# A change to a kernel

A Trainium2 kernel in raw Bass. Each change is traced through the code before it is run; then its result is given, and at the end why.

## The inputs

The reference program's inputs, by name, type and shape:

~~~text
L0_attn_x: float32 [2, 2048, 128]
L0_attn_w_q: float32 [128, 1024]
L0_attn_w_k: float32 [128, 1024]
L0_attn_w_v: float32 [128, 2048]
L0_attn_w_a: float32 [128, 16]
L0_attn_w_b: float32 [128, 16]
L0_attn_w_g: float32 [128, 2048]
L0_attn_w_out: float32 [2048, 128]
L0_attn_A_log: float32 [16]
L0_attn_dt_bias: float32 [16]
L0_attn_conv_q: float32 [1024, 4]
L0_attn_conv_k: float32 [1024, 4]
L0_attn_conv_v: float32 [2048, 4]
L0_attn_norm_w: float32 [128]
L0_ffn_wqkv: float32 [2, 128, 1536]
L0_ffn_q_scale: float32 [2, 64]
L0_ffn_k_scale: float32 [2, 64]
L0_ffn_wo: float32 [2, 512, 128]
L0_ffn_ln_g: float32 [2, 128]
L0_ffn_ln_b: float32 [2, 128]
L0_ffn_w1: float32 [2, 128, 682]
L0_ffn_b1: float32 [2, 682]
L0_ffn_w2: float32 [2, 341, 128]
L0_ffn_b2: float32 [2, 128]
L1_attn_time_maa_x: float32 [128]
L1_attn_time_maa: float32 [4, 1, 1, 128]
L1_attn_maa_w1: float32 [128, 128]
L1_attn_maa_w2: float32 [4, 32, 128]
L1_attn_decay_w1: float32 [64, 128]
L1_attn_decay_w2: float32 [64, 128]
L1_attn_aaa_w1: float32 [16, 128]
L1_attn_aaa_w2: float32 [16, 128]
L1_attn_kkk_w1: float32 [16, 128]
L1_attn_kkk_w2: float32 [16, 128]
L1_attn_gate_w1: float32 [128, 128]
L1_attn_gate_w2: float32 [128, 128]
L1_attn_ma_w1: float32 [16, 128]
L1_attn_ma_w2: float32 [16, 128]
L1_attn_mk_w1: float32 [16, 128]
L1_attn_mk_w2: float32 [16, 128]
L1_attn_time_decay: float32 [128]
L1_attn_time_faaaa: float32 [128]
L1_attn_time_aaaaa: float32 [128]
L1_attn_time_misc_a: float32 [128]
L1_attn_time_misc_k: float32 [128]
L1_attn_Wr: float32 [128, 128]
L1_attn_Wk: float32 [128, 128]
L1_attn_Wv: float32 [128, 128]
L1_attn_Wo: float32 [128, 128]
L1_attn_ln_w: float32 [128]
L1_attn_ln_b: float32 [128]
L1_ffn_wqkv: float32 [2, 128, 1536]
L1_ffn_q_scale: float32 [2, 64]
L1_ffn_k_scale: float32 [2, 64]
L1_ffn_wo: float32 [2, 512, 128]
L1_ffn_ln_g: float32 [2, 128]
L1_ffn_ln_b: float32 [2, 128]
L1_ffn_w1: float32 [2, 128, 682]
L1_ffn_b1: float32 [2, 682]
L1_ffn_w2: float32 [2, 341, 128]
L1_ffn_b2: float32 [2, 128]
~~~

## The kernel

This version passes the check below. Parts that the changes do not touch are left out, as marked.

~~~python
from contextlib import ExitStack, contextmanager
import numpy as np
import concourse.bass as bass
from concourse import mybir
F32 = mybir.dt.float32
ALU = mybir.AluOpType
ACT = mybir.ActivationFunctionType
AX_X = mybir.AxisListType.X
P = 128
B, T, D = 2, 2048, 128
NC = T // P
HALF = P // 2
# ... lines 13 to 32 left out
        cols = np.array([c for c in i if (c // s) % 2 == 0])
# ... lines 34 to 39 left out
    def __init__(self, sem, per, primed=False):
        self.sem, self.per, self.primed = sem, per, primed
    def prime(self, eng):
        assert self.primed
        eng.sem_inc(self.sem, self.per)
    def now(self, turn, k=None):
        k = self.per - 1 if k is None else k
        return self.sem, turn * self.per + (self.per * self.primed + k + 1)
    def before(self, turn, k=None):
# ... lines 49 to 67 left out
        self.eng, self.sem, self.per, self.k, self.turn = eng, sem, per, 0, 0
# ... lines 69 to 84 left out
        ps = ctx.enter_context(nc.psum_tensor("ps_xT", [P, 8, 4, P], F32))
# ... lines 86 to 110 left out
def gated_delta(nc, A, cst, xT, x1T, sems):
    names = ["w_q", "w_k", "w_v", "w_a", "w_b", "w_g", "w_out", "A_log", "dt_bias", "conv_q", "conv_k", "conv_v", "norm_w"]
    W = {n: A["L0_attn_" + n] for n in names}
    with ExitStack() as ctx:
        def sb(name, shape):
            return ctx.enter_context(nc.sbuf_tensor("gd_" + name, shape, F32))
# ... lines 117 to 123 left out
        S = sb("S", [P, H // 2, DV])
        mhalf = sb("mhalf", [P, 2 * H])
        ps = [ctx.enter_context(nc.psum_tensor(f"gd_ps{i}", [P, 512], F32)) for i in range(8)]
# ... lines 127 to 170 left out
        qk = sb("qk", [P, 2 * H, DK])
        v = sb("v", [P, H, DV])
        gate = sb("gate", [P, H, DV])
        qT = sb("qT", [P, H // 2, P])
        kT = sb("kT", [P, H // 2, P])
# ... lines 176 to 179 left out
        X = sb("X", [P, H, P])
# ... lines 181 to 193 left out
        Tm, o, R = gV, decay, v
        PT, yT, y, squares = scratch, X, delta, X
# ... lines 196 to 202 left out
        def sig(name, per, primed=False):
            return Signal(sems("gd_" + name), per, primed)
# ... lines 205 to 211 left out
        t_mm, t_out = sig("qk_turned", 4), sig("qkT", 4)
# ... lines 213 to 233 left out
        SLICE = [2, 3, 0, 1, 4, 5, 6, 7]
# ... lines 235 to 238 left out
        def half(gi):
            return slice(64 * (gi % 2), 64 * (gi % 2) + 64)
# ... lines 241 to 251 left out
        with nc.Block() as block:
# ... lines 253 to 270 left out
            def _(pe):
                w = lambda pair_: pe.wait_ge(*pair_)
                ident = cst[:, C_IDENT:C_IDENT + P]
                def project(n, i):
                    if 2 <= i < 4 or i >= 6:
                        w(proj_out.now(n, i - 2))
                    elif i >= 4:
                        w(t_out.now(n, i - 2))
                    for t in range(TAPS if i < 8 else 1):
                        ins = pe.matmul(ps[4 + i % 2][:], xwin[:, t:t + P] if i < 8 else xwin[:, PAD:PAD + P],
                                        taps[:, t, 512 * SLICE[i]:512 * (SLICE[i] + 1)] if i < 8 else w_g[:, 512 * (i - 8):512 * (i - 7)],
                                        start=(t == 0), stop=(t == TAPS - 1 or i >= 8))
                    ins.then_inc(proj_mm.sem, 1)
# ... lines 284 to 288 left out
                def mid(n):
# ... lines 290 to 295 left out
                    for part, normed in ((1, kn_s), (0, qn_s)):
# ... lines 297 to 304 left out
                        for g0 in range(0, G, 2):
                            w(t_out.now(n, 2 * (1 - part) + g0 // 2))
                            w(exp_s.now(n, g0 + 1) if part else nA_s.now(n, g0 + 1))
                            for k in range(HG):
                                for gi in (g0, g0 + 1):
                                    at = pair(HG * gi + k)
# ... lines 311 to 317 left out
                def late(n, b):
# ... lines 319 to 321 left out
                    for g0 in range(0, G, 2):
                        w(PT_s.now(n, g0 + 1)); w(S_s.before(n, g0 + 1))
                        for k in range(HG):
                            for gi in (g0, g0 + 1):
                                at = pair(HG * gi + k)
# ... lines 327 to 329 left out
                    for g0 in range(0, G, 2):
# ... lines 331 to 334 left out
                        for k in range(HG):
                            for gi in (g0, g0 + 1):
                                at = pair(HG * gi + k)
# ... lines 338 to 409 left out
            def _(act):
                yT_s.prime(act)
                w = lambda pair_: act.wait_ge(*pair_)
                def project(n, i):
                    w(proj_mm.now(n, i))
                    src = ps[4 + i % 2][:]
                    if i < 4:
                        dst = qk[:, 8 * SLICE[i]:8 * (SLICE[i] + 1)].rearrange("p (k two) x -> p two k x", two=2)
                        src = src.rearrange("p (two k x) -> p two k x", two=2, k=4)
                    else:
                        dst = (v[:, 4 * (i - 4):4 * (i - 3)] if i < 8 else gate[:, 4 * (i - 8):4 * (i - 7)]).rearrange("p h x -> p (h x)")
                    act.activation(dst, src, ACT.Silu).then_inc(proj_out.sem, 1)
# ... lines 422 to 426 left out
                def mid(n):
# ... lines 428 to 432 left out
                    for q in range(4):
                        w(t_mm.now(n, q))
                        dst = (kT if q < 2 else qT)[:, 4 * (q % 2):4 * (q % 2) + 4]
# ... lines 436 to 477 left out
            def _(dve):
# ... lines 479 to 488 left out
                def decays(n):
                    w(e_ab_s.now(n))
                    a, t0, t1, t2, t3 = e_ab[:, 0:H], *(t[:] for t in tmp[:4])
# ... lines 492 to 508 left out
                def norms(n):
                    cn.start(n)
                    for i, first in enumerate((H, 0)):
                        w(sq_s.now(n, i))
                        part = slice(first, first + H)
                        cn.link(dve.tensor_reduce(sq_sum[:, part], scratch[:].rearrange("p h (two x) -> p (h two) x", two=2)[:, part], AX_X, ALU.add))
                        if first:
                            dve.tensor_scalar(sq_sum[:, part], sq_sum[:, part], 1e-6, None, ALU.add).then_inc(ss_s.sem, 1)
                        else:
                            dve.tensor_scalar(sq_sum[:, part], sq_sum[:, part], 1e-6, float(DK), ALU.add, ALU.mult).then_inc(ss_s.sem, 1)
                    cn.end()
                    for i, (first, done) in enumerate(((H, kn_s), (0, qn_s))):
                        w(rn_s.now(n, i))
                        part = slice(first, first + H)
                        dve.tensor_tensor(qk[:, part], qk[:, part], r_norm[:, part].unsqueeze(2).to_broadcast([P, H, DK]), ALU.mult).then_inc(done.sem, 1)
# ... lines 524 to 552 left out
                def late(n):
# ... lines 554 to 560 left out
                    for l, s in enumerate(LEVELS):
                        for gi in range(G):
                            w(z_mm.now(n, G * l + gi))
                            mask = cst[:, C_MERGE + 64 * l:C_MERGE + 64 * (l + 1)].unsqueeze(1).to_broadcast([P, HG, 64])
# ... lines 565 to 620 left out
            def _(pool):
# ... lines 622 to 624 left out
                def early(n):
# ... lines 626 to 630 left out
                    for gi in range(G):
                        pool.tensor_tensor(heads(gV, gi), heads(g, gi).unsqueeze(2).to_broadcast([P, HG, P]),
                                           cst[:, C_UPTO:C_UPTO + P].unsqueeze(1).to_broadcast([P, HG, P]), ALU.mult).then_inc(gV_s.sem, 1)
                    for i, first in enumerate((H, 0)):
                        w(ss_s.now(n, i))
                        pool.tensor_tensor(r_norm[:, first:first + H], sq_sum[:, first:first + H], mhalf[:, 0:H], ALU.pow).then_inc(rn_s.sem, 1)
                def mid(n):
                    for gi in range(G):
                        w(exp_s.now(n, gi))
                        pool.tensor_tensor(heads(decay, gi), heads(decay, gi),
                                           cst[:, C_UPTO:C_UPTO + P].unsqueeze(1).to_broadcast([P, HG, P]), ALU.mult).then_inc(dec_s.sem, 1)
                    pool.memset(Tm[:], 0.0).then_inc(Tm_zero.sem, 1)
                def late(n):
                    w(t_mm.now(n)); w(dec_s.now(n))
                    for gi in range(G):
                        pool.tensor_tensor(k_dec(gi), of_group(gi, 1),
                                           heads(decay, gi)[:, :, P - 1:P].to_broadcast([P, HG, DK]), ALU.mult).then_inc(kd_s.sem, 1)
                    w(proj_out.now(n))
                    pool.tensor_tensor(gate[:], gate[:], norm_w[:].unsqueeze(1).to_broadcast([P, H, DV]), ALU.mult).then_inc(gate_s.sem, 1)
                def root(n):
                    for i in range(2):
                        w(oss_s.now(n, i))
                        part = slice(H // 2 * i, H // 2 * (i + 1))
                        pool.tensor_tensor(o_rn[:, part], tmp[4][:, part], mhalf[:, part], ALU.pow).then_inc(orn_s.sem, 1)
# ... lines 655 to 667 left out
AH, AD, WIN = 8, 64, 64
INNER = AH * AD
KEYS = WIN + P
# ... lines 671 to 674 left out
def rope_table():
    f = np.float32
    half = np.arange(0, AD, 2, dtype=f)
    inv = f(1.0) / np.power(f(10000.0), half / f(AD)).astype(f)
    t = np.arange(T, dtype=f)
    fr = (t[:, None] * inv[None, :]).astype(f)
    fr = np.concatenate([fr, fr], -1)
    base = (half + f(0.4 * AD)) / f(1.4 * AD)
    power = (t - f(T // 2)) / f(32.0)
    sc = np.power(base[None, :].astype(np.float64), power[:, None].astype(np.float64))
    sc = np.concatenate([sc, sc], -1)
    cos, sin = np.cos(fr.astype(np.float64)), np.sin(fr.astype(np.float64))
    sin = sin * np.where(np.arange(AD) < AD // 2, -1.0, 1.0)
    return np.stack([cos * sc * 8, sin * sc * 8, cos / sc, sin / sc], 1).astype(f)
def mask_table():
    p = np.arange(P)[:, None]
    i, j = p % WIN, np.arange(P)[None, :] - WIN
    seen = (j <= i) & (j >= i - WIN)
    return np.where(np.stack([seen & ((j >= 0) | (p >= WIN)), seen], 1), 0.0, NEG).astype(np.float32)
class LocalAttention:
    def __init__(self, nc, sems):
        def sig(name, per, primed=False):
# ... lines 697 to 711 stand in the diff
            return Signal(sems("ff_" + name), per, primed)
        self.f_loaded = sems("ff_loaded")
        self.f_h = sigf("h", 2)
        self.f_mean, self.f_xc, self.f_sq, self.f_var = sigf("mean_mm", 2), sigf("centred", 2), sigf("squares", 2), sigf("var_mm", 2)
        self.f_sd, self.f_rs, self.f_spread = sigf("variance", 2), sigf("rstd", 2), sigf("rstd_spread", 2)
        self.f_n, self.f_hn = sigf("scaled", 2), sigf("h_norm", 2)
        self.f_g_mm, self.f_a_mm, self.f_gelu, self.f_h2 = sigf("g_mm", 6), sigf("a_mm", 6, True), sigf("gelu", 6), sigf("hidden", 6)
        self.f_out, self.f_xo = sigf("out_mm", 2), sigf("x_out", 2, True)
        self.f_const = sems("ff_constants")
    def prime(self, nc):
# ... lines 722 to 735 stand in the diff
                self.f_xo.prime(dve)
def ffn_block(nc, A, cst, pre, xo, xa, sems):
    la = LocalAttention(nc, sems)
    la.prime(nc)
    W = {n: A[pre + n] for n in ("wqkv", "q_scale", "k_scale", "wo", "ln_g", "ln_b", "w1", "b1", "w2", "b2")}
    with ExitStack() as ctx:
        def sb(name, shape):
            return ctx.enter_context(nc.sbuf_tensor(pre + "sb_" + name, shape, F32))
        masks = sb("masks", [P, NC, P])
        rope = sb("rope", [P, NC, 4, AD])
        scales = sb("scales", [P, 4, AD])
        wqkv = sb("wqkv", [P, 3 * INNER])
        wo = sb("wo", [P, INNER // P, D])
        w1 = sb("w1", [P, 2 * HID])
        w2 = sb("w2", [P, 3, D])
        vecs = sb("vecs", [P, 9])
        ps = [ctx.enter_context(nc.psum_tensor(f"{pre}ps{i}", [P, 512], F32)) for i in range(8)]
        L = [ps[0:4], ps[4:8]]
        with nc.Block() as block:
# ... lines 755 to 758 left out
            def _(pool):
                pool.wait_ge(la.f_const, 16)
                pool.tensor_copy(masks[:, 2:NC], masks[:, 1:2].to_broadcast([P, NC - 2, P]))
        with nc.Fori(0, DEPTH) as layer:
            one = bass.ds(layer, 1)
            with nc.Block() as block:
                @block.sync
                def _(sp):
                    sp.dma_start(rope[:].rearrange("p c f d -> p c (f d)"), A["rope"].rearrange("(c p) f d -> p c (f d)", p=P)).then_inc(la.loaded, 16)
                    for i, n in enumerate(("q_scale", "k_scale")):
# ... lines 769 to 772 left out
                    sp.dma_start(wqkv[:], W["wqkv"][one].rearrange("o p n -> p (o n)")).then_inc(la.f_loaded, 16)
                    sp.dma_start(wo[:], W["wo"][one].rearrange("o (c p) n -> p (o c) n", p=P)).then_inc(la.f_loaded, 16)
# ... lines 775 to 779 left out
                    for i in range(2):
                        for k, (lo, hi) in enumerate(HID_CUTS):
                            sp.dma_start(vecs[0:hi - lo, 3 + 3 * i + k:4 + 3 * i + k],
                                         W["b1"][one, HID * i + lo:HID * i + hi].rearrange("o p -> p o")).then_inc(la.f_loaded, 16)
# ... lines 784 to 787 left out
                def _(dve):
                    dve.wait_ge(la.loaded, (layer + 1) * (16 * 7))
                    dve.tensor_tensor(rope[:], rope[:], scales[:].unsqueeze(1).to_broadcast([P, NC, 4, AD]), ALU.mult)
            attention_layer(nc, cst, xo, xa, la, masks, rope, wqkv, wo, ps, layer * NC, pre)
            feed_forward(nc, cst, xa, xo, la, w1, w2, vecs, L, layer * (T // FW), pre)
class TileSignal:
    def __init__(self, sem, per, primed=False):
        self.sem, self.per, self.ahead = sem, per, 2 * per * primed
    def prime(self, eng):
        assert self.ahead
        eng.sem_inc(self.sem, self.ahead)
    def now(self, tile, k=None):
        k = self.per - 1 if k is None else k
        return self.sem, tile * self.per + (self.ahead + k + 1)
    def ago(self, tile, back, k=None):
        assert self.ahead
        k = self.per - 1 if k is None else k
        return self.sem, tile * self.per + (self.ahead - back * self.per + k + 1)
def attention_layer(nc, cst, xin, xout, la, masks, rope, wqkv, wo, ps, turn0, pre):
    with ExitStack() as ctx:
        def sb(name, shape):
            return [ctx.enter_context(nc.sbuf_tensor(f"{pre}{name}{i}", shape, F32)) for i in range(2)]
        hT = sb("hT", [P, P])
        sq = sb("sq", [P, 2 * INNER])
        t1, t2 = sb("t1", [P, 2 * INNER]), sb("t2", [P, 2 * INNER])
        v, vs = sb("v", [P, AH, AD + 1]), sb("vs", [P, AH, AD + 1])
        ss, r = sb("ss", [P, 2 * AH]), sb("r", [P, 2 * AH])
        qT, kT = sb("qT", [P, AH // 2, P]), sb("kT", [P, AH // 2, KEYS])
        s, pT = sb("s", [P, 2, AH // 2, P]), sb("pT", [P, 2, AH // 2, P])
        mx, nb, rs = sb("mx", [P, 2, AH // 2]), sb("nb", [P, 2, AH // 2]), sb("rs", [P, 2, AH // 2])
# ... lines 818 to 827 stand in the diff
                dve.memset(mhalf[:], -0.5)
                for b in range(2):
                    dve.memset(v[b][:, :, AD:AD + 1], 1.0)
                    dve.memset(vs[b][:, :, AD:AD + 1], 1.0)
                    dve.memset(vs[b][0:WIN, :, 0:AD], 0.0)
                    dve.memset(kT[b][:, :, 0:WIN], 0.0)
        with nc.Block() as block:
# ... lines 835 to 967 stand in the diff
                        for k in range(4):
                            h = 2 * k + i
# ... lines 970 to 1048 stand in the diff
                        dve.reciprocal(rs[b][:, i], gathered(i)[:, :, AD]).then_inc(la.inv.sem, 1)
                    for i in range(2):
# ... lines 1051 to 1079 stand in the diff
        def sb(name, shape):
            return [ctx.enter_context(nc.sbuf_tensor(f"{pre}f_{name}{i}", shape, F32)) for i in range(2)]
        h, sq = sb("h", [P, FW]), sb("sq", [P, FW])
        var, rstd = sb("var", [P, FW // P]), sb("rstd", [P, FW // P])
        gl, h2 = sb("gl", [P, 3, FW]), sb("h2", [P, 3, FW])
        mhalf = sb("mhalf", [P, FW // P])[0]
        ones, ident = cst[:, C_ONES:C_ONES + P], cst[:, C_IDENT:C_IDENT + P]
        at = lambda b, c, shift=0: bass.ds(c * FW + (b * (PAD + T) + PAD - shift), FW)
        with nc.Block() as block:
            @block.vector
            def _(dve):
                dve.memset(mhalf[:], -0.5)
        with nc.Block() as block:
            @block.gpsimd
            def _(pool):
                w = lambda x: pool.wait_ge(*x)
                with pool.Fori(0, T // FW) as c:
                    n = turn0 + c
                    for b in range(2):
                        w(la.f_sd.now(n, b))
                        pool.tensor_tensor(rstd[b][:], var[b][:], mhalf[:], ALU.pow).then_inc(la.f_rs.sem, 1)
            @block.tensor
            def _(pe):
                w = lambda x: pe.wait_ge(*x)
                with pe.Fori(0, T // FW) as c:
# ... lines 1105 to 1108 left out
                    for b in range(2):
                        w(la.f_sq.now(n, b))
                        for j in range(FW // P):
                            ins = pe.matmul(L[b][1][:, j:j + 1], sq[b][:, P * j:P * (j + 1)], ones[:, 0:1], start=True, stop=True)
# ... lines 1113 to 1133 left out
            def _(act):
                w = lambda x: act.wait_ge(*x)
                with act.Fori(0, T // FW) as c:
                    n = turn0 + c
                    for b in range(2):
                        w(la.f_a_mm.before(n, 3 * b + 2))
                        act.activation(h[b][0:64], xin[0:64, at(b, c)], ACT.Copy)
                        act.activation(h[b][64:128], xin[64:128, at(b, c, 1)], ACT.Copy).then_inc(la.f_h.sem, 1)
# ... lines 1142 to 1173 left out
def post_norm(nc, cst, terms, dst, sems, tag):
    with ExitStack() as ctx:
        def sb(name, shape):
            return [ctx.enter_context(nc.sbuf_tensor(f"{tag}{name}{i}", shape, F32)) for i in range(2)]
        x, sq = sb("x", [P, FW]), sb("sq", [P, FW])
        var, rstd = sb("var", [P, FW // P]), sb("rstd", [P, FW // P])
        mhalf = sb("mhalf", [P, FW // P])[0]
        ps = [[ctx.enter_context(nc.psum_tensor(f"{tag}ps{b}{i}", [P, 512], F32)) for i in range(2)] for b in range(2)]
        ones, ident = cst[:, C_ONES:C_ONES + P], cst[:, C_IDENT:C_IDENT + P]
        at = lambda b, c: bass.ds(c * FW + (b * (PAD + T) + PAD), FW)
        sig = lambda name, primed=False: Signal(sems(tag + name), 2, primed)
        summed, mean, centred, squares = sig("summed"), sig("mean_mm"), sig("centred"), sig("squares")
# ... lines 1186 to 1239 left out
RH, RS = 16, 8
# ... lines 1241 to 1244 left out
CB = T // CS
BLK = 16
# ... lines 1247 to 1258 left out
def wkv_mixer(nc, A, cst, xin, xout, spare):
# ... lines 1260 to 1262 left out
    with ExitStack() as ctx:
        def sb(name, shape):
            return ctx.enter_context(nc.sbuf_tensor("wkv_" + name, shape, F32))
# ... lines 1266 to 1280 left out
def wkv_factors(nc, W, cst, xin, xp, fA, fB, fK, vT, gT, bon, cum, WoT, lnv, sems):
    MAA, R_, K_, V_, GATE, HW, HK, O_ = range(8)
    FT = FW // CB
    with ExitStack() as ctx:
        def sb(name, shape):
            return ctx.enter_context(nc.sbuf_tensor("wf_" + name, shape, F32))
# ... lines 1287 to 1294 left out
        ps = [ctx.enter_context(nc.psum_tensor(f"wf_ps{i}", [P, 512], F32)) for i in range(8)]
        L = [ps[0:4], ps[4:8]]
        ident = cst[:, C_IDENT:C_IDENT + P]
# ... lines 1298 to 1352 left out
        sq = [xm[i][:, 3] for i in range(2)]
        ex, eq, eb, ea = ut, [t[:] for t in hw], [t[:] for t in hk], [t[:] for t in xx]
        def sig(name, per=2, primed=False):
            return Signal(sems("wf_" + name), per, primed)
# ... lines 1357 to 1549 left out
def wkv_steps(nc, A, cst, xp, fA, fB, fK, vT, cum, S, sems):
    with ExitStack() as ctx:
        def sb(name, shape):
            return ctx.enter_context(nc.sbuf_tensor("ws_" + name, shape, F32))
# ... lines 1554 to 1561 left out
        ps_v = [ctx.enter_context(nc.psum_tensor(f"ws_ps_v{i}", [P, RS // 2, B, CB], F32)) for i in range(2)]
# ... lines 1563 to 1566 left out
        v_mm, vk_s = sems("ws_v_mm"), sems("ws_update_v")
        two = lambda t: t.rearrange("p (b n) -> p b n", b=B)
        v4, k4, a4, b4 = (two(t[:, 0:B * T]) for t in (vT, fK, fA, fB))
        at = lambda t: slice(CB * t, CB * (t + 1))
        rows = lambda t, b, n, s: t[:, b, at(s)].unsqueeze(1).to_broadcast([P, n, CB])
# ... lines 1572 to 1670 left out
        ident = cst[:, C_IDENT:C_IDENT + P]
        headsum = cst[:, C_HEADS:C_HEADS + P]
        head = cst[:, C_HEAD:C_HEAD + RH]
        ps_s = [ctx.enter_context(nc.psum_tensor(f"wo_ps_s{i}", [P, 512], F32)) for i in range(2)]
# ... lines 1675 to 1677 left out
        zero, m_s, t_mm, ev_s = (sems("wo_" + n) for n in ("zero", "M_spread", "M_turned", "MT"))
# ... lines 1679 to 1713 left out
                def residual(k, b):
                    dve.wait_ge(o_mm, nth(k, b) + 1)
                    dve.tensor_tensor(xout[:, tok(k, b)], ps_m[b][:], xin[:, tok(k, b)], ALU.add).then_inc(out_s, 1)
# ... lines 1717 to 1774 left out
                def project(k, b):
                    pe.wait_ge(g_s, nth(k, b) + 1)
                    pe.matmul(ps_m[b][:], WoT[:], y[b][:], start=True, stop=True).then_inc(o_mm, 1)
# ... lines 1778 to 1813 left out
                def squares(k, b):
                    act.wait_ge(cen_s, nth(k, b) + 1)
                    act.activation(ysq[b][:], y[b][:], ACT.Square).then_inc(sq_s, 1)
# ... lines 1817 to 1865 left out
        ps = ctx.enter_context(nc.psum_tensor("out_ps", [P, 8, 4, P], F32))
# ... lines 1867 to 1923 left out
    arrays.update(constants=constant_table(), rope=rope_table(), masks=mask_table(), wkv_constants=wkv_table())
# ... lines 1925 to 1930 left out
~~~

## The check

Each version is built for the chip and then run in the instruction-level simulator with its race detector on. The run must end, and the outputs must be finite and agree with the reference within bounds. A version can fail by a data race, a semaphore race, a deadlock, NaN or inf, wrong values, a read of memory that it has not written, or a refusal by the build. The simulator fills memory that was never written with NaN and refuses most reads of bytes that still belong to an earlier tile.

## Change 1, to the kernel above

~~~diff
--- before.py
+++ after.py
@@ -697,15 +697,17 @@
             return TileSignal(sems("la_" + name), per, primed)
         self.loaded = sems("la_loaded")
         self.h = sig("h", 1)
-        self.qkv_mm = sig("qkv_mm", 3, True)
-        self.sq, self.v, self.rope = sig("squares", 2), sig("v", 1), sig("rope", 2)
-        self.ssum, self.ss, self.r = sig("sum_of_squares", 2), sig("ss", 2), sig("inv_norm", 2)
-        self.ksum, self.qk = sig("keys_added", 1), sig("qk", 2)
-        self.t_mm, self.qkT = sig("qk_turned", 2), sig("qkT", 2)
+        self.k_mm, self.q_mm, self.v_mm = sig("k_mm", 1), sig("q_mm", 1), sig("v_mm", 1, True)
+        self.rot_k, self.rot_q = sig("k_rotated", 1), sig("q_rotated", 1)
+        self.sq_k, self.sq_q, self.sum_k, self.sum_q = sig("k_squares", 1), sig("q_squares", 1), sig("k_square_sums", 1), sig("q_square_sums", 1)
+        self.ss_k, self.ss_q, self.r_k, self.r_q = sig("k_ss", 1), sig("q_ss", 1), sig("k_inv_norm", 1), sig("q_inv_norm", 1)
+        self.k_sum, self.q_sum, self.k_normed = sig("k_added", 1), sig("q_added", 1), sig("k_normed", 1)
+        self.tk_mm, self.tq_mm = sig("k_turned", 1), sig("q_turned", 1)
+        self.kT, self.qT, self.v = sig("kT", 1, True), sig("qT", 1, True), sig("v", 2, True)
         self.sim_mm, self.masked, self.top = sig("sim_mm", 2), sig("masked", 2, True), sig("max", 2)
-        self.nb, self.kh, self.p = sig("neg_max", 2), sig("k_halo", 1, True), sig("p", 2)
+        self.nb, self.kh, self.p = sig("neg_max", 2), sig("k_halo", 1, True), sig("p", 2, True)
         self.pt_mm, self.pT = sig("p_turned", 2), sig("pT", 2)
-        self.av_mm, self.vh, self.inv = sig("av_mm", 1), sig("v_halo", 1, True), sig("inv_sums", 2)
+        self.av_mm, self.vh, self.inv = sig("av_mm", 2), sig("v_halo", 1, True), sig("inv_sums", 2)
         self.o, self.ot_mm, self.oT = sig("o", 2, True), sig("o_turned", 1), sig("oT", 1)
         self.out_mm, self.xo = sig("out_mm", 1), sig("x_out", 1, True)
         def sigf(name, per, primed=False):
@@ -722,14 +724,18 @@
         with nc.Block() as block:
             @block.tensor
             def _(pe):
-                self.qkv_mm.prime(pe)
+                self.v_mm.prime(pe)
                 self.f_a_mm.prime(pe)
             @block.scalar
             def _(act):
-                self.vh.prime(act)
+                self.kT.prime(act)
+                self.qT.prime(act)
+                self.v.prime(act)
+                self.p.prime(act)
             @block.vector
             def _(dve):
                 self.kh.prime(dve)
+                self.vh.prime(dve)
                 self.o.prime(dve)
                 self.masked.prime(dve)
                 self.xo.prime(dve)
@@ -818,10 +824,24 @@
         o, oT = sb("o", [P, AH // 2, 2, AD]), sb("oT", [P, INNER // P, P])
         mhalf = ctx.enter_context(nc.sbuf_tensor(pre + "mhalf", [P, AH], F32))
         ident = cst[:, C_IDENT:C_IDENT + P]
+        Q, K = slice(0, INNER), slice(INNER, 2 * INNER)
+        ps_k, ps_q, ps_v, ps_o = ps[0], ps[1], ps[2], ps[7]
+        ps_s, ps_p = ps[3:5], ps[5:7]
         half = lambda i: slice(64 * i, 64 * i + 64)
         at = lambda b, c, shift=0: bass.ds(c * P + (b * (PAD + T) + PAD - shift), P)
         tile = lambda b, c: turn0 * 2 + (2 * c + b)
-        gathered = lambda i: ps[6 + i][:, 0:4 * (AD + 1)].rearrange("p (k x) -> p k x", k=4)
+        gathered = lambda i: ps_p[i][:, 0:4 * (AD + 1)].rearrange("p (k x) -> p k x", k=4)
+        by_head = lambda x: x.rearrange("p (h d) -> p h d", h=AH)
+        ahead = lambda b, c, n: ((b + n) % 2, c + (b + n) // 2)
+        outside = lambda c: isinstance(c, int) and not 0 <= c < NC
+        def pipeline(eng, step):
+            for t in range(-3, 0):
+                step(t % 2, t // 2)
+            with eng.Fori(0, NC - 2) as c:
+                step(0, c)
+                step(1, c)
+            for t in range(2 * NC - 4, 2 * NC):
+                step(t % 2, t // 2)
         with nc.Block() as block:
             @block.vector
             def _(dve):
@@ -835,133 +855,162 @@
             @block.gpsimd
             def _(pool):
                 w = lambda x: pool.wait_ge(*x)
-                def project(b, c):
+                def normed(b, c):
+                    if outside(c):
+                        return
                     t = tile(b, c)
-                    w(la.rope.now(t, 0))
-                    ks = t1[b][:, INNER:2 * INNER]
-                    pool.tensor_tensor(ks, ks, t2[b][:, INNER:2 * INNER], ALU.add).then_inc(la.ksum.sem, 1)
-                    w(la.rope.now(t, 1))
-                    pool.tensor_tensor(t1[b][:, 0:INNER], t1[b][:, 0:INNER], t2[b][:, 0:INNER], ALU.add).then_inc(la.qk.sem, 1)
-                    w(la.ss.now(t, 0))
                     rk, rq = r[b][:, AH:2 * AH], r[b][:, 0:AH]
-                    pool.tensor_tensor(rk, ss[b][:, AH:2 * AH], mhalf[:, 0:AH], ALU.pow).then_inc(la.r.sem, 1)
-                    w(la.ksum.now(t)); w(la.r.now(t, 0))
-                    k3 = ks.rearrange("p (h d) -> p h d", h=AH)
-                    pool.tensor_tensor(k3, k3, rk.unsqueeze(2).to_broadcast([P, AH, AD]), ALU.mult).then_inc(la.qk.sem, 1)
-                    w(la.ss.now(t, 1))
-                    pool.tensor_tensor(rq, ss[b][:, 0:AH], mhalf[:, 0:AH], ALU.pow).then_inc(la.r.sem, 1)
-                project(0, 0)
-                project(1, 0)
-                with pool.Fori(0, NC - 1) as c:
-                    project(0, c + 1)
-                    project(1, c + 1)
+                    w(la.rot_k.now(t))
+                    pool.tensor_tensor(t1[b][:, K], t1[b][:, K], t2[b][:, K], ALU.add).then_inc(la.k_sum.sem, 1)
+                    w(la.ss_k.now(t))
+                    pool.tensor_tensor(rk, ss[b][:, AH:2 * AH], mhalf[:, 0:AH], ALU.pow).then_inc(la.r_k.sem, 1)
+                    w(la.k_sum.now(t)); w(la.r_k.now(t))
+                    k3 = by_head(t1[b][:, K])
+                    pool.tensor_tensor(k3, k3, rk.unsqueeze(2).to_broadcast([P, AH, AD]), ALU.mult).then_inc(la.k_normed.sem, 1)
+                    w(la.rot_q.now(t))
+                    pool.tensor_tensor(t1[b][:, Q], t1[b][:, Q], t2[b][:, Q], ALU.add).then_inc(la.q_sum.sem, 1)
+                    w(la.ss_q.now(t)); w(la.p.ago(t, 2))
+                    pool.tensor_tensor(rq, ss[b][:, 0:AH], mhalf[:, 0:AH], ALU.pow).then_inc(la.r_q.sem, 1)
+                def step(b, c):
+                    normed(*ahead(b, c, 3))
+                pipeline(pool, step)
             @block.tensor
             def _(pe):
                 w = lambda x: pe.wait_ge(*x)
-                def project(b, c):
+                def project_k(b, c):
+                    if outside(c):
+                        return
                     t = tile(b, c)
-                    w(la.h.now(t))
-                    for j in (1, 0, 2):
-                        if j < 2:
-                            w(la.masked.ago(t, 1, j))
-                        pe.matmul(ps[j][:], hT[b][:], wqkv[:, INNER * j:INNER * (j + 1)], start=True, stop=True).then_inc(la.qkv_mm.sem, 1)
-                def turn_qk(b, c, j):
+                    w(la.h.now(t)); w(la.kT.ago(t, 1))
+                    pe.matmul(ps_k[:], hT[b][:], wqkv[:, INNER:2 * INNER], start=True, stop=True).then_inc(la.k_mm.sem, 1)
+                def project_q(b, c):
+                    if outside(c):
+                        return
                     t = tile(b, c)
-                    w(la.qk.now(t, j))
-                    if j:
-                        w(la.v.now(t))
+                    w(la.qT.ago(t, 1))
+                    pe.matmul(ps_q[:], hT[b][:], wqkv[:, 0:INNER], start=True, stop=True).then_inc(la.q_mm.sem, 1)
+                def project_v(b, c):
+                    if outside(c):
+                        return
+                    t = tile(b, c)
+                    w(la.v.ago(t, 1))
+                    pe.matmul(ps_v[:], hT[b][:], wqkv[:, 2 * INNER:3 * INNER], start=True, stop=True).then_inc(la.v_mm.sem, 1)
+                def turn_k(b, c):
+                    if outside(c):
+                        return
+                    w(la.k_normed.now(tile(b, c)))
                     for k in range(4):
-                        c0 = INNER * j + P * k
-                        ins = pe.transpose(ps[3 - j][:, P * k:P * (k + 1)], t1[b][:, c0:c0 + P], ident)
-                    ins.then_inc(la.t_mm.sem, 1)
+                        ins = pe.transpose(ps_k[:, P * k:P * (k + 1)], t1[b][:, INNER + P * k:INNER + P * (k + 1)], ident)
+                    ins.then_inc(la.tk_mm.sem, 1)
+                def turn_q(b, c):
+                    if outside(c):
+                        return
+                    t = tile(b, c)
+                    w(la.q_sum.now(t)); w(la.sq_q.now(t))
+                    for k in range(4):
+                        ins = pe.transpose(ps_q[:, P * k:P * (k + 1)], t1[b][:, P * k:P * (k + 1)], ident)
+                    ins.then_inc(la.tq_mm.sem, 1)
                 def scores(b, c):
+                    if outside(c):
+                        return
                     t = tile(b, c)
-                    w(la.qkT.now(t)); w(la.sq.now(t))
+                    w(la.kT.now(t)); w(la.qT.now(t))
+                    w(la.masked.ago(t, 1))
                     for k in range(4):
                         for i in range(2):
                             for wd in range(2):
                                 rows = half(wd) if k or i or wd else slice(0, P)
-                                ins = pe.matmul(ps[i][rows, P * k:P * (k + 1)], qT[b][half(i), k, rows],
+                                ins = pe.matmul(ps_s[i][rows, P * k:P * (k + 1)], qT[b][half(i), k, rows],
                                                 kT[b][half(i), k, WIN * wd:WIN * wd + P], start=True, stop=True)
                             if k == 3:
                                 ins.then_inc(la.sim_mm.sem, 1)
-                def turn_p(b, c):
+                def turn_p(b, c, i):
+                    if outside(c):
+                        return
                     t = tile(b, c)
-                    w(la.xo.ago(t, 1))
-                    for i in range(2):
-                        w(la.p.now(t, i))
-                        for k in range(4):
-                            ins = pe.transpose(ps[4 + i][:, P * k:P * (k + 1)], s[b][:, i, k], ident)
-                        ins.then_inc(la.pt_mm.sem, 1)
-                def values(b, c):
+                    w(la.p.now(t, i)); w(la.o.ago(t, 1, i))
+                    for k in range(4):
+                        ins = pe.transpose(ps_p[i][:, P * k:P * (k + 1)], s[b][:, i, k], ident)
+                    ins.then_inc(la.pt_mm.sem, 1)
+                def values(b, c, i):
+                    if outside(c):
+                        return
                     t = tile(b, c)
-                    w(la.pT.now(t)); w(la.v.now(t)); w(la.o.ago(t, 1))
+                    w(la.pT.now(t, i)); w(la.v.now(t)); w(la.vh.ago(t, 2))
                     for k in range(4):
-                        for i in range(2):
-                            for wd in range(2):
-                                ins = pe.matmul(gathered(i)[half(wd), k], pT[b][:, i, k, half(wd)], (v if wd else vs)[b][:, 2 * k + i], start=True, stop=True)
+                        for wd in range(2):
+                            ins = pe.matmul(gathered(i)[half(wd), k], pT[b][:, i, k, half(wd)], (v if wd else vs)[b][:, 2 * k + i], start=True, stop=True)
                     ins.then_inc(la.av_mm.sem, 1)
                 def turn_o(b, c):
+                    if outside(c):
+                        return
                     t = tile(b, c)
-                    w(la.o.now(t))
+                    w(la.o.now(t)); w(la.xo.ago(t, 1))
                     for k in range(4):
-                        ins = pe.transpose(ps[4][:, P * k:P * (k + 1)], o[b][:, k].rearrange("p i d -> p (i d)"), ident)
+                        ins = pe.transpose(ps_o[:, P * k:P * (k + 1)], o[b][:, k].rearrange("p i d -> p (i d)"), ident)
                     ins.then_inc(la.ot_mm.sem, 1)
                 def output(b, c):
+                    if outside(c):
+                        return
                     w(la.oT.now(tile(b, c)))
                     for k in range(4):
-                        ins = pe.matmul(ps[5][:, 0:P], wo[:, k], oT[b][:, k], start=(k == 0), stop=(k == 3))
+                        ins = pe.matmul(ps_o[:, 0:P], wo[:, k], oT[b][:, k], start=(k == 0), stop=(k == 3))
                     ins.then_inc(la.out_mm.sem, 1)
-                def score_alone(b, c):
-                    turn_qk(b, c, 0)
-                    turn_qk(b, c, 1)
-                    scores(b, c)
-                def score_and_gather(b1, c1, b, c):
-                    turn_p(b, c)
-                    turn_qk(b1, c1, 0)
-                    values(b, c)
-                    turn_qk(b1, c1, 1)
-                    scores(b1, c1)
+                def step(b, c):
+                    project_k(*ahead(b, c, 3))
+                    project_q(*ahead(b, c, 3))
+                    scores(*ahead(b, c, 2))
+                    project_v(*ahead(b, c, 2))
+                    turn_p(*ahead(b, c, 1), 0)
                     turn_o(b, c)
+                    turn_p(*ahead(b, c, 1), 1)
                     output(b, c)
-                project(0, 0)
-                score_alone(0, 0)
-                project(1, 0)
-                with pe.Fori(0, NC - 1) as c:
-                    score_and_gather(1, c, 0, c)
-                    project(0, c + 1)
-                    score_and_gather(0, c + 1, 1, c)
-                    project(1, c + 1)
-                score_and_gather(1, NC - 1, 0, NC - 1)
-                turn_p(1, NC - 1)
-                values(1, NC - 1)
-                turn_o(1, NC - 1)
-                output(1, NC - 1)
+                    turn_k(*ahead(b, c, 3))
+                    values(*ahead(b, c, 1), 0)
+                    turn_q(*ahead(b, c, 3))
+                    values(*ahead(b, c, 1), 1)
+                pipeline(pe, step)
             @block.scalar
             def _(act):
                 w = lambda x: act.wait_ge(*x)
                 def shifted(b, c):
-                    w(la.qkv_mm.ago(tile(b, c), 2))
+                    if outside(c):
+                        return
+                    w(la.v_mm.ago(tile(b, c), 2))
                     act.activation(hT[b][0:64], xin[0:64, at(b, c)], ACT.Copy)
                     act.activation(hT[b][64:128], xin[64:128, at(b, c, 1)], ACT.Copy).then_inc(la.h.sem, 1)
-                def project(b, c):
+                def squares(b, c):
+                    if outside(c):
+                        return
                     t = tile(b, c)
-                    for i, j in enumerate((1, 0)):
-                        if i == 1:
-                            w(la.qkv_mm.now(t, 2)); w(la.vh.ago(t, 2))
-                            vp = ps[2][:].rearrange("p (h d) -> p h d", h=AH)
-                            act.activation(v[b][:, :, 0:AD], vp, ACT.Copy)
-                            act.activation(vs[b][WIN:P, :, 0:AD], vp[0:WIN], ACT.Copy).then_inc(la.v.sem, 1)
-                        w(la.rope.now(t, i))
-                        act.activation(sq[b][:, INNER * j:INNER * (j + 1)], ps[j][:], ACT.Square).then_inc(la.sq.sem, 1)
+                    w(la.k_mm.now(t))
+                    act.activation(sq[b][:, K], ps_k[:], ACT.Square).then_inc(la.sq_k.sem, 1)
+                    w(la.q_mm.now(t))
+                    act.activation(sq[b][:, Q], ps_q[:], ACT.Square).then_inc(la.sq_q.sem, 1)
                 def copy_q(b, c):
-                    w(la.t_mm.now(tile(b, c), 0))
-                    act.activation(qT[b][:].rearrange("p h x -> p (h x)"), ps[3][:], ACT.Copy).then_inc(la.qkT.sem, 1)
+                    if outside(c):
+                        return
+                    w(la.tq_mm.now(tile(b, c)))
+                    act.activation(qT[b][:].rearrange("p h x -> p (h x)"), ps_q[:], ACT.Copy).then_inc(la.qT.sem, 1)
                 def copy_k(b, c):
+                    if outside(c):
+                        return
                     t = tile(b, c)
-                    w(la.t_mm.now(t, 1)); w(la.kh.ago(t, 2))
-                    act.activation(kT[b][:, :, WIN:KEYS], ps[2][:].rearrange("p (h x) -> p h x", h=4), ACT.Copy).then_inc(la.qkT.sem, 1)
+                    w(la.tk_mm.now(t)); w(la.kh.ago(t, 2))
+                    act.activation(kT[b][:, :, WIN:KEYS], ps_k[:].rearrange("p (h x) -> p h x", h=4), ACT.Copy).then_inc(la.kT.sem, 1)
+                def copy_v(b, c):
+                    if outside(c):
+                        return
+                    t = tile(b, c)
+                    w(la.v_mm.now(t)); w(la.vh.ago(t, 2))
+                    act.activation(v[b][:, :, 0:AD], by_head(ps_v[:]), ACT.Copy).then_inc(la.v.sem, 1)
+                def copy_v_shifted(b, c):
+                    if outside(c):
+                        return
+                    act.activation(vs[b][WIN:P, :, 0:AD], by_head(ps_v[0:WIN]), ACT.Copy).then_inc(la.v.sem, 1)
                 def exponentials(b, c):
+                    if outside(c):
+                        return
                     t = tile(b, c)
                     for i in range(2):
                         w(la.nb.now(t, i))
@@ -970,79 +1019,96 @@
                             ins = act.activation(s[b][:, i, k], s[b][:, i, k], ACT.Exp, scale=r[b][:, h:h + 1], bias=nb[b][:, i, k:k + 1])
                         ins.then_inc(la.p.sem, 1)
                 def copy_p(b, c):
+                    if outside(c):
+                        return
                     for i in range(2):
                         w(la.pt_mm.now(tile(b, c), i))
-                        act.activation(pT[b][:, i].rearrange("p k x -> p (k x)"), ps[4 + i][:], ACT.Copy).then_inc(la.pT.sem, 1)
-                def keep_v(b, c):
-                    w(la.av_mm.now(tile(b, c)))
-                    act.activation(vs[b][0:WIN, :, 0:AD], v[b][P - WIN:P, :, 0:AD], ACT.Copy).then_inc(la.vh.sem, 1)
+                        act.activation(pT[b][:, i].rearrange("p k x -> p (k x)"), ps_p[i][:], ACT.Copy).then_inc(la.pT.sem, 1)
                 def copy_o(b, c):
+                    if outside(c):
+                        return
                     w(la.ot_mm.now(tile(b, c)))
-                    act.activation(oT[b][:].rearrange("p k x -> p (k x)"), ps[4][:], ACT.Copy).then_inc(la.oT.sem, 1)
-                def score_and_gather(b1, c1, b, c):
-                    copy_p(b, c)
-                    copy_q(b1, c1)
-                    copy_k(b1, c1)
-                    keep_v(b, c)
+                    act.activation(oT[b][:].rearrange("p k x -> p (k x)"), ps_o[:], ACT.Copy).then_inc(la.oT.sem, 1)
+                def step(b, c):
+                    shifted(*ahead(b, c, 3))
+                    copy_q(*ahead(b, c, 2))
+                    squares(*ahead(b, c, 3))
+                    exponentials(*ahead(b, c, 1))
                     copy_o(b, c)
-                    exponentials(b1, c1)
-                shifted(0, 0)
-                shifted(1, 0)
-                project(0, 0)
-                copy_q(0, 0)
-                copy_k(0, 0)
-                exponentials(0, 0)
-                project(1, 0)
-                with act.Fori(0, NC - 1) as c:
-                    shifted(0, c + 1)
-                    score_and_gather(1, c, 0, c)
-                    project(0, c + 1)
-                    shifted(1, c + 1)
-                    score_and_gather(0, c + 1, 1, c)
-                    project(1, c + 1)
-                score_and_gather(1, NC - 1, 0, NC - 1)
-                copy_p(1, NC - 1)
-                keep_v(1, NC - 1)
-                copy_o(1, NC - 1)
+                    copy_p(*ahead(b, c, 1))
+                    copy_v(*ahead(b, c, 2))
+                    copy_k(*ahead(b, c, 3))
+                    copy_v_shifted(*ahead(b, c, 2))
+                pipeline(act, step)
             @block.vector
             def _(dve):
                 w = lambda x: dve.wait_ge(*x)
-                def rotate(b, c):
+                def rotate(b, c, x, cols, j):
+                    xh = by_head(x)
+                    a, z = by_head(t1[b][:, cols]), by_head(t2[b][:, cols])
+                    tb = [rope[:, bass.ds(c, 1), 2 * j + i, :].to_broadcast([P, AH, AD]) for i in range(2)]
+                    dve.tensor_tensor(a, xh, tb[0], ALU.mult)
+                    dve.tensor_tensor(z[:, :, 0:32], xh[:, :, 32:64], tb[1][:, :, 0:32], ALU.mult)
+                    return dve.tensor_tensor(z[:, :, 32:64], xh[:, :, 0:32], tb[1][:, :, 32:64], ALU.mult)
+                def rotate_k(b, c):
+                    if outside(c):
+                        return
+                    w(la.sq_k.now(tile(b, c)))
+                    rotate(b, c, ps_k[:], K, 1).then_inc(la.rot_k.sem, 1)
+                def rotate_q(b, c):
+                    if outside(c):
+                        return
+                    w(la.sq_q.now(tile(b, c)))
+                    rotate(b, c, ps_q[:], Q, 0).then_inc(la.rot_q.sem, 1)
+                def norm_k(b, c):
+                    if outside(c):
+                        return
                     t = tile(b, c)
-                    for i, j in enumerate((1, 0)):
-                        w(la.qkv_mm.now(t, i))
-                        for i, dst in enumerate((t1, t2)):
-                            d = dst[b][:, INNER * j:INNER * (j + 1)].rearrange("p (h d) -> p h d", h=AH)
-                            x = ps[j][:].rearrange("p (h d) -> p h d", h=AH)
-                            tb = rope[:, bass.ds(c, 1), 2 * j + i, :].to_broadcast([P, AH, AD])
-                            if i == 0:
-                                dve.tensor_tensor(d, x, tb, ALU.mult)
-                            else:
-                                dve.tensor_tensor(d[:, :, 0:32], x[:, :, 32:64], tb[:, :, 0:32], ALU.mult)
-                                dve.tensor_tensor(d[:, :, 32:64], x[:, :, 0:32], tb[:, :, 32:64], ALU.mult).then_inc(la.rope.sem, 1)
-                def norms(b, c, i):
+                    sk = ss[b][:, AH:2 * AH]
+                    w(la.sq_k.now(t))
+                    dve.tensor_reduce(sk, by_head(sq[b][:, K]), AX_X, ALU.add).then_inc(la.sum_k.sem, 1)
+                    w(la.sum_k.now(t))
+                    dve.scalar_tensor_tensor(sk, sk, 1e-24, sk, ALU.max, ALU.max).then_inc(la.ss_k.sem, 1)
+                def norm_q(b, c):
+                    if outside(c):
+                        return
                     t = tile(b, c)
-                    j = 1 - i
-                    w(la.sq.now(t, i))
-                    sj = ss[b][:, AH * j:AH * (j + 1)]
-                    dve.tensor_reduce(sj, sq[b][:, INNER * j:INNER * (j + 1)].rearrange("p (h d) -> p h d", d=AD), AX_X, ALU.add).then_inc(la.ssum.sem, 1)
-                    w(la.ssum.now(t, i))
-                    dve.scalar_tensor_tensor(sj, sj, 1e-24, sj, ALU.max, ALU.max).then_inc(la.ss.sem, 1)
-                def scores(b, c):
+                    sk = ss[b][:, 0:AH]
+                    w(la.sq_q.now(t))
+                    dve.tensor_reduce(sk, by_head(sq[b][:, Q]), AX_X, ALU.add).then_inc(la.sum_q.sem, 1)
+                    w(la.sum_q.now(t))
+                    dve.scalar_tensor_tensor(sk, sk, 1e-24, sk, ALU.max, ALU.max).then_inc(la.ss_q.sem, 1)
+                def mask(b, c):
+                    if outside(c):
+                        return
                     t = tile(b, c)
                     for i in range(2):
                         w(la.sim_mm.now(t, i))
-                        dve.tensor_tensor(s[b][:, i], ps[i][:].rearrange("p (k x) -> p k x", k=4),
+                        dve.tensor_tensor(s[b][:, i], ps_s[i][:].rearrange("p (k x) -> p k x", k=4),
                                           masks[:, bass.ds(c, 1), :].to_broadcast([P, 4, P]), ALU.add).then_inc(la.masked.sem, 1)
+                def maxima(b, c):
+                    if outside(c):
+                        return
+                    t = tile(b, c)
                     for i in range(2):
                         w(la.masked.now(t, i))
                         dve.tensor_reduce(mx[b][:, i], s[b][:, i], AX_X, ALU.max).then_inc(la.top.sem, 1)
-                    w(la.r.now(t, 1))
+                    w(la.r_q.now(t))
                     for i in range(2):
                         w(la.top.now(t, i))
                         dve.scalar_tensor_tensor(nb[b][:, i], mx[b][:, i], -1.0, r[b][:, i:AH:2], ALU.mult, ALU.mult).then_inc(la.nb.sem, 1)
+                def keep_k(b, c):
+                    if outside(c):
+                        return
                     dve.tensor_copy(kT[b][:, :, 0:WIN], kT[b][:, :, P:P + WIN]).then_inc(la.kh.sem, 1)
+                def keep_v(b, c):
+                    if outside(c):
+                        return
+                    w(la.av_mm.now(tile(b, c)))
+                    dve.tensor_copy(vs[b][0:WIN, :, 0:AD], v[b][P - WIN:P, :, 0:AD]).then_inc(la.vh.sem, 1)
                 def scale_o(b, c):
+                    if outside(c):
+                        return
                     t = tile(b, c)
                     w(la.av_mm.now(t))
                     for i in range(2):
@@ -1051,29 +1117,22 @@
                         w(la.inv.now(t, i))
                         dve.tensor_tensor(o[b][:, :, i], gathered(i)[:, :, 0:AD], rs[b][:, i].unsqueeze(2).to_broadcast([P, 4, AD]), ALU.mult).then_inc(la.o.sem, 1)
                 def residual(b, c):
+                    if outside(c):
+                        return
                     w(la.out_mm.now(tile(b, c)))
-                    dve.tensor_tensor(xout[:, at(b, c)], ps[5][:, 0:P], xin[:, at(b, c)], ALU.add).then_inc(la.xo.sem, 1)
-                def score_and_gather(b1, c1, b, c):
-                    norms(b1, c1, 0)
-                    norms(b1, c1, 1)
+                    dve.tensor_tensor(xout[:, at(b, c)], ps_o[:, 0:P], xin[:, at(b, c)], ALU.add).then_inc(la.xo.sem, 1)
+                def step(b, c):
                     scale_o(b, c)
-                    scores(b1, c1)
-                rotate(0, 0)
-                norms(0, 0, 0)
-                norms(0, 0, 1)
-                scores(0, 0)
-                rotate(1, 0)
-                with dve.Fori(0, NC - 1) as c:
-                    score_and_gather(1, c, 0, c)
-                    residual(0, c)
-                    rotate(0, c + 1)
-                    score_and_gather(0, c + 1, 1, c)
-                    residual(1, c)
-                    rotate(1, c + 1)
-                score_and_gather(1, NC - 1, 0, NC - 1)
-                residual(0, NC - 1)
-                scale_o(1, NC - 1)
-                residual(1, NC - 1)
+                    keep_v(b, c)
+                    rotate_k(*ahead(b, c, 3))
+                    norm_k(*ahead(b, c, 3))
+                    rotate_q(*ahead(b, c, 3))
+                    mask(*ahead(b, c, 2))
+                    norm_q(*ahead(b, c, 3))
+                    maxima(*ahead(b, c, 2))
+                    residual(b, c)
+                    keep_k(*ahead(b, c, 2))
+                pipeline(dve, step)
 FW = 512
 def feed_forward(nc, cst, xin, xout, la, w1, w2, vecs, L, turn0, pre):
     with ExitStack() as ctx:
~~~

### Trace

1. Hunks in order.
 - Signals: `qkv_mm`, `sq`, `rope`, `ssum`, `ss`, `r`, `qk`, `t_mm`, `qkT` become separate k, q and v signals. `kT`, `qT`, `v` and `p` become primed; `v` and `av_mm` now count 2 per tile.
 - Priming: `v_mm` by PE; `kT`, `qT`, `v`, `p` by ACT; `vh` moves to DVE.
 - Bank names: `ps_k`, `ps_q`, `ps_v` are 0, 1, 2; `ps_s` is 3, 4; `ps_p` is 5, 6; `ps_o` is 7. `pipeline`, `ahead` and `outside` are new.
 - GpSimd, PE, ACT and DVE bodies become a `step` that handles tiles t to t+3. `keep_v` moves from ACT to DVE.

2. Trip indices. Step t=-3 calls `step(1, -2)`, and `ahead(1, -2, 3)` gives (0, 0), tile 0. For n=2 it gives (1, -1), which `outside` drops. Steps -3 to -1 are unrolled. The loop covers c=0..13, t=0..27, and its largest chunk is 13 + 4//2 = 15. The tail is t=28..31; at t=29, n=3 gives (0, 16), dropped. Every helper therefore runs for tiles 0..31 once, in order.

3. Signal arithmetic. With per 1, primed, `ahead` is 2: `now(0)` is 3, `ago(0,2)` is 1 and `ago(0,1)` is 2, both met by the prime. For `p` and `v` the prime is 4 and `ago(0,2)` is 2. Layer 1 starts at tile 32 and its `ago` counts were completed by tiles 30 and 31. Each semaphore is incremented by one engine, which also primes it: `vh` is DVE in both places, `v` and `p` are ACT in both.

4. Is bank 0 ever overwritten early? `project_k(t)` waits `la.kT.ago(t, 1)`, the copy of the previous tile. `squares` waits `k_mm`; `rotate_k` waits `sq_k`, so ACT and DVE do not read together. `turn_k` waits `k_normed`, behind `rot_k` on GpSimd. `copy_k` waits `tk_mm`. Bank 1 has the same chain through `sq_q`, `rot_q`, `q_sum`, `tq_mm` and `qT.ago`. Both rings are closed.

5. Bank 2: `copy_v_shifted` has no wait of its own, but it follows `copy_v` on ACT, a strict FIFO by the Trainium skill's "PSUM — Partial Sum Buffer", and that one waited for `v_mm`. `project_v(t)` waits `la.v.ago(t, 1)`, both copies of the previous tile. Its `hT` was awaited by `project_k` of the same tile, one step earlier.

6. Banks 3 and 4: `scores(t)` waits `masked.ago(t, 1)`, and `mask` waits `sim_mm` per i. Row tiles stay one per bank, since `half(i)` goes to `ps_s[i]`. The first matmul writes all 128 rows and wd=1 then rewrites the upper half, in issue order with `start=True`.

7. Banks 5 and 6 now hold both transposed p and gathered values. Could `turn_p(t+1, i)` overwrite gathered values of tile t? It waits `la.o.ago(t, 1, i)`; o(t,i) is the last read of `gathered(i)`, and its reciprocal was awaited through `la.inv.now(t, i)`. Could `values(t, i)` overwrite p before the copy? `w(la.pT.now(t, i))` stops that. `scale_o` waits for both `av_mm` counts, which arrive in i order because the Trainium skill's "TensorE: Matmul & The Clock Gate" has matmuls completing in program order.

8. Bank 7: `turn_o(t)` waits `xo.ago(t, 1)`, the residual of the previous tile; `output` waits `oT`, so ACT has finished reading. The four accumulating matmuls are consecutive, with no other group in that bank.

9. SBUF double buffers, tile t+2 over tile t.
 - `hT`: `shifted` waits `v_mm.ago(…, 2)`; that tile's k and q matmuls were issued earlier on PE.
 - `t1`, `t2`: `rotate_k(t+2)` follows `sq_k`, hence `k_mm(t+2)`, later on PE than `turn_k(t)`, which waited for GpSimd. The q side follows `turn_q(t)` likewise.
 - `s`: `mask(t+2)` needs `sim_mm(t+2)`, after `turn_p(t, i)` on PE.
 - `pT`, `qT`, `oT`, `o`: each rewrite waits on a PE event later than the matmul that read the older tile.

10. Is `sq[b][:, Q]` rewritten while `norm_q` of two tiles back still reads? `squares(t+2)` waits only `q_mm(t+2)`. That needs `qT(t+1)`, then `turn_q(t+1)`, then `q_sum(t+1)` on GpSimd. Before issuing that sum, GpSimd passed `w(la.ss_q.now(t))`, which follows the reduce through `sum_q`. It is ordered transitively.

11. `r[b]` holds the q norm until the exponentials read it. The pow for t waits `w(la.p.ago(t, 2))`, count k=1, so both halves of exponentials(t-2) have finished; `nb(t-2)`, which reads the same columns, came before them. `nb(t)` is written after `r_q.now(t)`, so it too follows p(t-2).

12. Halos. `keep_k(t)` has no wait, but `mask(t)` on the same DVE queue waited for both `sim_mm`, so scores have read `kT`. `copy_k(t+2)` waits `kh.ago`. `keep_v(t)` waits `av_mm`, and that implies `v.now(t)`. `copy_v(t+2)` waits `vh.ago(t, 2)`, covering `v` and the later shifted write. `values` also waits `vh.ago(t, 2)`, the halo from the same sequence's last chunk. Tiles 0 and 1 read the zero memsets. On DVE the copy has one SBUF input, so the two-input quadrant rule in the Trainium skill's "VectorE: DVE Perf Modes" is not touched.

13. Deadlock, step t. ACT `shifted(t+3)` needs `v_mm(t+1)` and `copy_q(t+2)` needs `turn_q(t+2)`, both from PE's step t-1. PE projects, scores, then `turn_p(t+1,0)` needs exponentials(t+1), whose `nb` came in DVE step t-1. `turn_o(t)` needs `scale_o(t)`, first on DVE. `copy_o`, `output`, `copy_p` follow. `turn_k(t+3)` needs `norm_k` and `rotate_k`, early on DVE, and GpSimd's previous `r_q(t+2)` needed p(t), already done. `residual(t)` comes after `maxima(t+2)`, whose `r_q(t+2)` is equally available. No wait reaches backwards into its own engine's later work. At t=-3 tile 0's projection, norm and k copy run; at t=31 only `turn_o`, `copy_o`, `output`, `scale_o`, `keep_v` and `residual` do.

14. Values. Turned q stays unnormalised, and `scale=r[b][:, h:h + 1]` with `nb` built from the same r supplies the norm. `rotate` keeps tables 2j and 2j+1, with j=1 for k. Every masked row of `ps_s` is written by some wd.

15. Semaphores in `la_` grow from 29 to 39. The Trainium skill gives 256; the kernel's total cannot be formed because allocations and the `sems` helper are left out. No SBUF or PSUM tensor is added.

16. Weighing. No unordered access, cycle or unwritten read turned up. The riskiest new access is the GpSimd pow into `r[b]` while exponentials of two tiles back may read it; `w(la.ss_q.now(t)); w(la.p.ago(t, 2))` closes it. The ten extra semaphores remain as a smaller doubt. The forecast is a pass.

Verdict before the run: it passes the check (chance of passing: 85 in 100).

### Result

The version passed the check. It also gave the right result on a Trainium2 chip.

## Why change 1 passed

A near version failed with a data race:

~~~text
PsumBankConflict: PSUM bank conflict (core 0): Activation READ(L0_ffn_ps0) and the earlier DVE READ(L0_ffn_ps0) both use PSUM bank 0, partitions 0-31, and nothing orders them: the earlier instruction is DVE instruction #4943 and engine Activation is only synchronized with DVE instructions through #4940.
Prior Instruction I-4753 : DVE TensorTensor out=[dt.float32@L0_ffn_t20_set+544:[[1024, 128], [64, 8], [1, 32]]] in=[dt.float32@L0_ffn_ps0_set:[[512, 128], [64, 8], [1, 32]], dt.float32@L0_ffn_sb_rope_set+224:[[4096, 128], [0, 8], [1, 32]]] op=AluOpType.mult  update:S[la_k_rotated]++1
[cut]
~~~

From that version to this one:

~~~diff
--- before.py
+++ after.py
@@ -1054,10 +1054,10 @@
                     if outside(c):
                         return
-                    w(la.k_mm.now(tile(b, c)))
+                    w(la.sq_k.now(tile(b, c)))
                     rotate(b, c, ps_k[:], K, 1).then_inc(la.rot_k.sem, 1)
                 def rotate_q(b, c):
                     if outside(c):
                         return
-                    w(la.q_mm.now(tile(b, c)))
+                    w(la.sq_q.now(tile(b, c)))
                     rotate(b, c, ps_q[:], Q, 0).then_inc(la.rot_q.sem, 1)
                 def norm_k(b, c):
@@ -1131,6 +1131,6 @@
                     norm_q(*ahead(b, c, 3))
                     maxima(*ahead(b, c, 2))
+                    residual(b, c)
                     keep_k(*ahead(b, c, 2))
-                    residual(b, c)
                 pipeline(dve, step)
 FW = 512
~~~

The easiest break is bank 0, `ps_k`, which ACT reads in `squares` and DVE reads in `rotate_k`. `w(la.sq_k.now(tile(b, c)))` keeps it right. That count comes from the Square itself, so ACT has left the bank before DVE enters. `w(la.sq_q.now(tile(b, c)))` does the same for `ps_q`.

The near version waited on `la.k_mm` and `la.q_mm` there. `squares` waits for those same counts, so both engines were released together. The message names the third multiply of `rotate_k`: it increments `la_k_rotated`, and its output offset 544 is 512 + 32, which is `z[:, :, 32:64]` in the K half. The ACT read is likely the Square over `ps_k[:]`, since `copy_k` comes behind `rot_k`, `k_normed` and `tk_mm`; the ACT instruction itself is cut off.

Two reads are enough. The message reports READ against READ, and the Trainium skill's "PSUM — Partial Sum Buffer" counts reads against reads on one bank and quadrant as a collision. The kernel before the change ordered the pair the other way round: ACT waited `la.rope.now(t, i)` before its Square.

Later users are closed too: `turn_k` waits `k_normed`, and `project_k` waits `la.kT.ago(t, 1)`. The near version's behaviour on a chip is not run.

The trace in hindsight. Step 4 decided it: "`rotate_k` waits `sq_k`, so ACT and DVE do not read together" is exactly the order the near version lacked, and the step extends it to bank 1. Recounted and agreeing: tiles 0 to 31, the largest loop chunk 15, primes of 2 and 4, and 29 to 39 `la_` semaphores. Step 16 named the pow into `r[b]` as the riskiest access; that one is closed as stated, while the near version's run failed on the pair of step 4. Step 15 left the semaphore total open because allocations are left out; the build and the chip run settle that it fits.

To carry over. When a reworked pipeline has ACT and DVE both read one PSUM bank, check that one engine waits on the other's completion count, directly or through the waits of other engines, and not merely on the matmul that feeds both, because two reads of one bank and quadrant also collide.
